# A change to a kernel

A Trainium2 kernel in raw Bass. Each change is traced through the code before it is run; then its result is given, and at the end why.

## The inputs

From the reference program:

~~~python
kernel_name = 'mk_adj_resnorm_d2_adj_r2_8d173a'
~~~

The reference program's inputs, by name, type and shape:

~~~text
x: float32 [64, 128, 256]
adj: int32 [128, 128]
L0_gnn_W_heads: float32 [4, 256, 256]
L0_gnn_a_heads: float32 [4, 512]
L0_gnn_W_out: float32 [1024, 256]
L0_gnn_a_out: float32 [512]
L0_gnn_w1: float32 [256, 256]
L0_gnn_b1: float32 [256]
L0_gnn_w2: float32 [256, 256]
L0_gnn_b2: float32 [256]
L0_gnn_ln_gamma: float32 [256]
L0_gnn_ln_beta: float32 [256]
L1_gnn_Wq: float32 [256, 256]
L1_gnn_bq: float32 [256]
L1_gnn_Wk: float32 [256, 256]
L1_gnn_bk: float32 [256]
L1_gnn_Wv: float32 [256, 256]
L1_gnn_bv: float32 [256]
L1_gnn_Wo: float32 [256, 256]
L1_gnn_bo: float32 [256]
~~~

## The kernel

This version passes the check below. Parts that the changes do not touch are left out, as marked.

~~~python
from contextlib import ExitStack
import concourse.bass as bass
from concourse import mybir
F32 = mybir.dt.float32
F32R = mybir.dt.float32r
BF16 = mybir.dt.bfloat16
I32 = mybir.dt.int32
ALU = mybir.AluOpType
ACT = mybir.ActivationFunctionType
AX = mybir.AxisListType.X
P = 128
F = 256
KC = F // P
G = 2
HA = 4
O1 = HA * F
K1 = O1 // P
HM = 8
DH = F // HM
RT = P // DH
OB = HM // RT
MASKED = -1e11
SLOPE = 0.01
EPS = 1e-5
LAGS = {"X": 0, "A": 1, "B": 2, "D": 3, "C": 4, "E": 5}
LOW = 32
# ... lines 27 to 33 stand in the diff
    ("x1_t", "b7", "D", "x1_t_low"), ("add2_scores", "b4", "B", "leaky2"), ("qk_probs_t_1", "d0", "C", "qk_pt_ready_1"),
    ("q", "b5", "D", "q_ready"), ("mha_t", "b6", "C", "mha_t_low"), ("f_t", "b4", "X", "f_t_low"),
    ("k", "b7", "D", "k_ready"), ("p2_t", "b5", "B", "p2_t_ready"), ("gat_1", "d0", "A", "gat_ready_1"),
    ("gat2", "b4", "B", "gat2_ready"),
]
PLACE = {product: place for product, place, _, _ in PRODUCTS}
class Count:
    def __init__(self, base, step=0, turn=None):
        self.base, self.step, self.turn = base, step, turn
    def first(self, n):
        return self.turn is None and self.base == n
    def plus(self, n):
        return Count(self.base + n, self.step, self.turn)
    def times(self, n):
        return Count(self.base * n, self.step * n, self.turn)
    def half(self):
        return Count(self.base // 2, self.step // 2, self.turn)
    def value(self):
        return self.base if self.turn is None else self.turn * self.step + self.base
def build(nc, x, xT, adj, W_heads, W_headsT, a_heads, W_out, W_outT, a_out, w1, b1, w2, b2, ln_gamma, ln_beta,
          WqT, bq, WkT, bk, WvT, bv, WoT, bo, eye, pick, pick2, out):
    NB = x.shape[0]
    NG = NB // G
# ... lines 57 to 61 left out
    with ExitStack() as ctx:
        def sb(name, shape, dt=F32):
            return ctx.enter_context(nc.sbuf_tensor(name, shape, dt))
# ... lines 65 to 81 left out
        pick2_r = sb("pick2_r", [4, 2, P], F32R)
        ones_r = sb("ones_r", [P, P], F32R)
        colsum = sb("colsum", [P, F + 2])
# ... lines 85 to 95 stand in the diff
        x_t = parts("x_t", [P, KC, G, P])
        f_t = sb("f_t", [LOW + 2 * HA, G, P], F32R)
        add_p = sb("add_p", [P, HA, G, P])
# ... lines 99 to 104 left out
        gat_g = sb("gat_g", [P, G, O1])
        gat_gp = parts("gat_gp", [P, G, K1, P])
# ... lines 107 to 117 left out
        y2 = shared[:, 1024:2048].rearrange("p (a b n) -> p a b n", a=2, b=G)
        gat2_gp = parts("gat2_gp", [P, KC, G, P])
        hid = sb("hid", [P, KC, G, P])
        hid_p = parts("hid_p", [P, KC, G, P])
# ... lines 122 to 135 left out
        q_s = sb("q_s", [P, OB, G, P])
        k_s = sb("k_s", [P, OB, G, P])
        v_s = sb("v_s", [P, G, HM, DH])
        qk_p = sb("qk_p", [P, RT, OB, G, P])
        qk_max = sb("qk_max", [P, RT, OB * G])
        qk_pt = sb("qk_pt", [P, RT, OB, G, P])
        qk_sum = sb("qk_sum", [P, RT, OB * G])
        qk_rec = sb("qk_rec", [P, RT, OB * G])
        mha_t = parts("mha_t", [P, KC, G, P])
        stats2 = sb("stats2", [P, G, 6])
# ... lines 146 to 151 stand in the diff
        stage_s = qk_pt[:].rearrange("p a b c d -> p (a b c d)")
        stage_s2 = out_s[:].rearrange("p a b c -> p (a b c)")
        stage_wt = gat_g[:].rearrange("p b n -> p (b n)").rearrange("p (h oc c) -> p h oc c", h=HA, oc=KC)
        stage_wot = qk_p[:].rearrange("p a b c d -> p (a b c d)").rearrange("p (oc k) -> p oc k", oc=KC)
        ones = y[:, 0, 0:P]
        pick_f = add_p[0:LOW + 2 * HA].rearrange("p h b m -> p (h b) m")
# ... lines 158 to 161 left out
        small_w = [(w1, w1_w), (w2, w2_w), (WqT, wq_w), (WkT, wk_w), (WvT, wv_w), (WoT, wp_w)]
# ... lines 163 to 169 left out
        for name in ("b4", "b5", "b6", "b7"):
            bank[name] = ctx.enter_context(nc.psum_tensor(name, [P, 512], F32))
        def at(product):
            return bank[PLACE[product]]
        by_name = {}
        def sems(names):
            new = {n: ctx.enter_context(nc.semaphore(n)) for n in names.split()}
            by_name.update(new)
            return new
        pe_done = sems("ffn1_done f_t_done qk_scores_done_0 qk_scores_done_1 ffn2_done add_scores_done_0 "
# ... lines 180 to 196 stand in the diff
        prepared = sems("heads_t_landed heads_landed masks_landed out_landed small_landed pool_constants head_scores "
                        "head_scores_copied wf_high wf_parts idents_ready mask_ready wh_high wh_low out_scores "
                        "out_scores_copied wo_high wo_parts ones_ready sums_done b1_ready small_high small_low")
        def flat(t, names):
            return t.rearrange(f"p {names} -> p ({names})")
        block = ctx.enter_context(nc.Block())
        def iterations(eng, body):
            def one(it):
                g = {s: it.plus(-lag) for s, lag in LAGS.items()}
                live = {s for s, c in g.items() if it.turn is not None or 0 <= c.base < NG}
                body(g, live, it)
# ... lines 208 to 215 left out
        def _(sp):
            sp.dma_start(stage_wt, W_headsT).then_inc(prepared["heads_t_landed"], 16)
            for kc in range(KC):
                sp.dma_start(stage_w.rearrange("p (k h o) -> p k h o", k=KC, h=HA)[:, kc],
                             W_heads.rearrange("h (k p) o -> k p h o", k=KC)[kc]).then_inc(prepared["heads_landed"], 16)
            def body(g, live, it):
                if it.first(1):
                    sp.dma_start(stage_wot, W_outT).then_inc(prepared["out_landed"], 16)
                    sp.dma_start(stage_wo[:, :, 0:F], W_out.rearrange("(k p) n -> p k n", p=P))\
                        .then_inc(prepared["out_landed"], 16)
                if it.first(2):
# ... lines 227 to 236 stand in the diff
                    if g["X"].base >= 2:
                        sp.wait_ge(dve_done["x_t_low"], g["X"].plus(-1).value())
                    sp.dma_start(x_in[:, par], xT[:, g["X"].value()]).then_inc(x_landed[par], 16)
                if "B" in live:
                    par = g["B"].base % 2
                    if g["B"].base >= 2:
                        sp.wait_ge(pool_done["xb_ready"], g["B"].plus(-1).value())
# ... lines 244 to 250 stand in the diff
                sp.wait_ge(stored[par], 16 * (NG // 2))
        @block.tensor
        def _(pe):
            def read(product, it):
                ring = [p for p in PRODUCTS if p[1] == PLACE[product]]
                here = [p[0] for p in ring].index(product)
                for back in range(1, 8 * len(ring)):
                    _, _, stage, last_read = ring[(here - back) % len(ring)]
                    before = it.plus((here - back) // len(ring) - LAGS[stage])
                    if it.turn is not None or 0 <= before.base < NG:
                        return by_name[last_read], before.plus(1).value()
# ... lines 262 to 279 left out
            def body(g, live, it):
                X, A, B, D, C, E = [stage in live for stage in "XABDCE"]
                n_x, n_a, n_b, n_d, n_c, n_e = [g[stage].plus(1).value() for stage in "XABDCE"]
# ... lines 283 to 285 left out
                if it.first(2):
                    pe.wait_ge(prepared["wo_parts"], 1)
                    pe.wait_ge(dve_done["gat_ready_0"], 1)
# ... lines 289 to 301 left out
                if A:
                    pe.wait_ge(dve_done["f_t_low"], n_a)
# ... lines 304 to 316 left out
                if C:
                    pe.wait_ge(act_done["q_ready"], n_c)
                    pe.wait_ge(act_done["k_ready"], n_c)
# ... lines 320 to 335 left out
                if E:
                    pe.wait_ge(*read("proj", it))
                    ps = at("proj")
                    pe.wait_ge(act_done["mha_t_high"], n_e)
                    pe.wait_ge(dve_done["mha_t_low"], n_e)
# ... lines 341 to 344 left out
                if D:
                    pe.wait_ge(*read("ffn1", it))
                    ps = at("ffn1")
                    pe.wait_ge(act_done["gat2_high"], n_d)
                    pe.wait_ge(dve_done["gat2_low"], n_d)
                    for fc in range(KC):
                        mm = split_product(ps[:, fc * F:(fc + 1) * F],
                                           chunks(w1_w, lambda t, k: t[:, k, fc * P:(fc + 1) * P]),
                                           chunks(gat2_gp, lambda t, k: t[:, k].rearrange("p b n -> p (b n)")))
                    mm.then_inc(pe_done["ffn1_done"], 1)
# ... lines 355 to 361 stand in the diff
                    mm.then_inc(pe_done[f"wh2_done_{b}"], 1)
                if B:
                    wh2_product(0)
                if C:
# ... lines 366 to 370 left out
                    mm.then_inc(pe_done["v_done"], 1)
                if D:
                    pe.wait_ge(*read("ffn2", it))
                    ps = at("ffn2")
                    pe.wait_ge(dve_done["hid_low"], n_d)
# ... lines 376 to 402 left out
                if A:
                    pe.wait_ge(dve_done["add_norm"], n_a)
# ... lines 405 to 412 left out
                def qk_probs_transposed(half):
                    pe.wait_ge(*read(f"qk_probs_t_{half}", it))
                    ps = at(f"qk_probs_t_{half}")
                    pe.wait_ge(pool_done[f"qk_norm_{half}"], n_c)
# ... lines 417 to 423 left out
                if B:
                    pe.wait_ge(*read("f2_t", it))
                    ps = at("f2_t")
                    pe.wait_ge(dve_done["f2_low"], n_b)
# ... lines 428 to 430 left out
                def gat_product(b):
                    pe.wait_ge(act_done["wh_ready_1"], n_a)
                    pe.wait_ge(act_done["p_t_ready_1"], n_a)
# ... lines 434 to 449 left out
                if D:
                    pe.wait_ge(*read("x1_t", it))
                    ps = at("x1_t")
                    pe.wait_ge(dve_done["x1_ready"], n_d)
# ... lines 454 to 458 left out
                if B:
                    pe.wait_ge(*read("add2_scores", it))
                    ps = at("add2_scores")
                    pe.wait_ge(dve_done["f2_t_ready"], n_b)
# ... lines 463 to 471 left out
                def qk_product(name, w):
                    pe.wait_ge(act_done["x1_t_high"], n_d)
                    pe.wait_ge(dve_done["x1_t_low"], n_d)
                    pe.wait_ge(*read(name, it))
                    ps = at(name)
                    for ob in range(OB):
                        mm = split_product(ps[:, ob * F:(ob + 1) * F],
                                           chunks(w, lambda t, k: t[:, k, ob * P:(ob + 1) * P]),
                                           chunks(x1_t, lambda t, k: t[:, k].rearrange("p b n -> p (b n)")))
                    mm.then_inc(pe_done[f"{name}_done"], 1)
                if D:
                    qk_product("q", wq_w)
                if C:
# ... lines 485 to 491 stand in the diff
                            for r in range(RT):
                                mm = pe.matmul(ps[r * DH:(r + 1) * DH, c:c + P], v_s[:, b, ob * RT + r, :],
                                               qk_pt[:, r, ob, b, :], start=True, stop=True)
                    mm.then_inc(pe_done["mha_t_done"], 1)
                if X:
                    pe.wait_ge(*read("f_t", it))
                    ps = at("f_t")
                    pe.wait_ge(act_done["x_t_high"], n_x)
                    pe.wait_ge(dve_done["x_t_low"], n_x)
# ... lines 501 to 505 left out
                if B:
                    pe.wait_ge(*read("p2_t", it))
                    ps = at("p2_t")
                    pe.wait_ge(dve_done["add2_norm"], n_b)
# ... lines 510 to 514 left out
                if B:
                    pe.wait_ge(*read("gat2", it))
                    ps = at("gat2")
                    pe.wait_ge(act_done["p2_t_ready"], n_b)
# ... lines 519 to 526 left out
        def _(act):
            act.dma_start(a_cols[:], a_heads).then_inc(prepared["heads_t_landed"], 16)
            act.dma_start(adj_s[:], adj).then_inc(prepared["masks_landed"], 16)
            act.dma_start(ident[:], eye).then_inc(prepared["masks_landed"], 16)
            act.dma_start(pick_f, pick).then_inc(prepared["masks_landed"], 16)
# ... lines 532 to 539 stand in the diff
                    for hp in range(HA // 2):
# ... lines 541 to 561 stand in the diff
                    a.then_inc(act_done[f"wh_ready_{b}"], 1)
                if it.first(1):
                    act.wait_ge(prepared["wh_low"], 1)
                if it.first(2):
                    act.wait_ge(prepared["small_landed"], small_all)
                    for i, (_, pair) in enumerate(small_w):
                        act.activation(pair[0][:], small_stage(i), ACT.Copy).then_inc(prepared["small_high"], 1)
                if A:
                    wh_copy(0)
                    wh_copy(1)
                if A:
                    for hp in range(2):
                        act.wait_ge(pe_done[f"p_t_done_{hp}"], n_a)
# ... lines 575 to 577 left out
                def qk_probs_copy(half):
                    act.wait_ge(pe_done[f"qk_probs_t_done_{half}"], n_c)
                    act.activation(qk_pt[:, 2 * half:2 * half + 2].rearrange("p r o b m -> p (r o b m)"),
                                   at(f"qk_probs_t_{half}")[:], ACT.Copy).then_inc(act_done[f"qk_pt_ready_{half}"], 1)
                if C:
                    qk_probs_copy(0)
                if X:
                    par = g["X"].base % 2
                    act.wait_ge(x_landed[par], g["X"].half().plus(1).times(16).value())
                    act.activation(x_t[0][:].rearrange("p k b n -> p (k b n)"), x_in[:, par], ACT.Copy)\
                        .then_inc(act_done["x_t_high"], 1)
                if it.first(0):
                    act.wait_ge(prepared["masks_landed"], 16 * 4)
                    act.activation(ident_r[:], ident[:], ACT.Copy).then_inc(prepared["idents_ready"], 1)
# ... lines 592 to 598 stand in the diff
                if D:
                    act.wait_ge(pe_done["x1_t_done"], n_d)
                    act.activation(x1_t[0][:].rearrange("p k b n -> p (k b n)"), at("x1_t")[:], ACT.Copy)\
                        .then_inc(act_done["x1_t_high"], 1)
                if B:
                    act.wait_ge(pe_done["add2_scores_done"], n_b)
                    act.activation(flat(add2_p[:], "b m"), at("add2_scores")[:, 0:G * P], ACT.Copy, scale=SLOPE)\
                        .then_inc(act_done["slope2"], 1)
                if A:
                    act.wait_ge(pe_done["gat_done_0"], n_a)
                    act.activation(gat_e[:, 0, :], at("gat_0")[:], ACT.Exp, bias=-1.0).then_inc(act_done["gat_exp_0"], 1)
                if it.first(1):
                    act.wait_ge(prepared["out_scores_copied"], 1)
                    act.activation(wo_w[0][:], stage_wo, ACT.Copy).then_inc(prepared["wo_high"], 1)
                if C:
                    qk_probs_copy(1)
                if B:
# ... lines 616 to 621 stand in the diff
                        a = act.activation(dst[:, ob].rearrange("p b n -> p (b n)"), at(name)[:, ob * F:(ob + 1) * F],
                                           ACT.Identity, bias=bias[:, ob:ob + 1])
                    a.then_inc(act_done[f"{name}_ready"], 1)
                if D:
# ... lines 626 to 639 stand in the diff
                        .then_inc(act_done["p2_t_ready"], 1)
                if A:
                    act.wait_ge(pe_done["gat_done_1"], n_a)
                    act.activation(gat_e[:, 1, :], at("gat_1")[:], ACT.Exp, bias=-1.0).then_inc(act_done["gat_exp_1"], 1)
                if B:
                    act.wait_ge(pe_done["gat2_done"], n_b)
                    act.activation(gat2_e.rearrange("p k b n -> p (k b n)"), at("gat2")[:], ACT.Exp,
                                   bias=-1.0).then_inc(act_done["gat2_exp"], 1)
                if B:
                    act.wait_ge(dve_done["gat2_ready"], n_b)
                    act.activation(gat2_gp[0][:], gat2_g, ACT.Copy).then_inc(act_done["gat2_high"], 1)
            iterations(act, body)
        @block.gpsimd
        def _(pool):
            pool.memset(stage_f[:], 0.0).then_inc(prepared["pool_constants"], 1)
# ... lines 655 to 664 stand in the diff
                pool.wait_ge(vare_ready, n)
                pool.tensor_tensor(rstd[:], vare[:], power[:], ALU.pow).then_inc(rstd_ready, 1)
            def body(g, live, it):
                A, D, C, E = ("A" in live), ("D" in live), ("C" in live), ("E" in live)
                n_a, n_d, n_c, n_e = [g[stage].plus(1).value() for stage in "ADCE"]
                if it.first(2):
                    for i, (_, pair) in enumerate(small_w):
                        pool.wait_ge(prepared["small_high"], i + 1)
                        pool.tensor_tensor(pair[1][:], small_stage(i), pair[0][:].bitcast(F32), ALU.subtract)\
                            .then_inc(prepared["small_low"], 1)
                def qk_normalise(half):
                    pool.wait_ge(act_done[f"qk_exp_{half}"], n_c)
                    pool.wait_ge(dve_done[f"qk_rec_ready_{half}"], n_c)
                    t = qk_p[:, 2 * half:2 * half + 2].rearrange("p r o b m -> p (r o b) m")
                    rec = flat(qk_rec[:, 2 * half:2 * half + 2], "r j")
                    pool.tensor_tensor(t, t, rec.unsqueeze(2).broadcast_to([P, 2 * OB * G, P]), ALU.mult)\
                        .then_inc(pool_done[f"qk_norm_{half}"], 1)
                if D:
                    par = g["D"].base % 2
                    pool.wait_ge(xres_landed[par], g["D"].half().plus(1).times(16).value())
                    for b in range(G):
                        p = pool.tensor_tensor(xb[:, b], x_res[:, par, b], beta_r[:], ALU.add)
                    p.then_inc(pool_done["xb_ready"], 1)
                    inverse_deviation(mv[:, :, 1], vare, dve_done["y_mv"], pool_done["vare_ready"], rstd, pool_done["rstd_ready"], n_d)
                if C:
                    qk_normalise(0)
                if D:
                    inverse_deviation(mv1[:, :, 1], vare1, dve_done["y1_mv"], pool_done["vare1_ready"], rstd1,
                                      pool_done["rstd1_ready"], n_d)
                if C:
                    qk_normalise(1)
                if D:
                    par = g["D"].base % 2
                    pool.wait_ge(dve_done["x1_ready"], n_d)
                    for b in range(G):
# ... lines 700 to 717 stand in the diff
                dve.tensor_copy(stage_f[:, :, c:c + 2 * HA].rearrange("p k (t h) -> p k h t", h=HA), scores)\
                    .then_inc(prepared["head_scores_copied"], 1)
            dve.wait_ge(prepared["head_scores_copied"], 2)
            dve.tensor_copy(wf_w[0][:], stage_f[:]).then_inc(prepared["wf_high"], 1)
            dve.wait_ge(prepared["wf_high"], 1)
            dve.tensor_tensor(wf_w[1][:], stage_f[:], wf_w[0][:].bitcast(F32), ALU.subtract)\
                .then_inc(prepared["wf_parts"], 1)
            dve.wait_ge(prepared["masks_landed"], 16 * 4)
            dve.tensor_scalar(mask4[:], adj_s[:].unsqueeze(1).broadcast_to([P, 4, P]), 0, MASKED, ALU.is_le, ALU.mult)\
                .then_inc(prepared["mask_ready"], 1)
            def row_stats(src, stats, ready):
# ... lines 729 to 731 left out
            def mean_variance(mv, stats, ready):
                for b in range(G):
                    d = dve.bn_aggr(mv[:, b], stats[:, b])
                d.then_inc(ready, 1)
            def body(g, live, it):
                X, A, B, D, C, E = [stage in live for stage in "XABDCE"]
                n_x, n_a, n_b, n_d, n_c, n_e = [g[stage].plus(1).value() for stage in "XABDCE"]
                if it.first(1):
                    dve.wait_ge(prepared["idents_ready"], 3)
                if it.first(2):
# ... lines 742 to 746 left out
                    dve.tensor_tensor(b1_c[:], b1_c[:], bank["d1"][:, 512:512 + KC], ALU.subtract).then_inc(prepared["b1_ready"], 1)
                    dve.wait_ge(prepared["b1_ready"], 1)
                if A:
                    for hp in range(HA // 2):
                        dve.wait_ge(act_done[f"slope_{hp}"], n_a)
# ... lines 752 to 754 left out
                if A:
                    dve.wait_ge(dve_done["leaky_1"], n_a)
                    p3 = add_p[:].rearrange("p h b m -> p (h b) m")
                    dve.tensor_reduce(add_max[:], p3, AX, ALU.max).then_inc(dve_done["add_max_ready"], 1)
                if A:
                    p3 = add_p[:].rearrange("p h b m -> p (h b) m")
                    dve.wait_ge(dve_done["add_max_ready"], n_a)
                    dve.tensor_tensor(p3, p3, add_max[:].unsqueeze(2).broadcast_to([P, HA * G, P]), ALU.subtract)\
                        .then_inc(dve_done["add_sub"], 1)
                def qk_less_max(half):
                    dve.wait_ge(pe_done[f"qk_scores_done_{half}"], n_c)
# ... lines 766 to 768 left out
                    dve.wait_ge(dve_done[f"qk_max_{half}"], n_c)
                    dve.tensor_tensor(qk_p[:, 2 * half:2 * half + 2].rearrange("p r o b m -> p (r o b) m"), s3,
                                      mx.unsqueeze(2).broadcast_to([P, 2 * OB * G, P]), ALU.subtract)\
                        .then_inc(dve_done[f"qk_sub_{half}"], 1)
                if C:
                    qk_less_max(0)
                if E:
                    par = g["E"].base % 2
                    dve.wait_ge(pe_done["proj_done"], n_e)
                    dve.wait_ge(pool_done["x1b_ready"], n_e)
                    dve.tensor_tensor(y2[:, par], at("proj")[:].rearrange("p (b n) -> p b n", b=G), x1b[:, par],
                                      ALU.add).then_inc(dve_done["y2_ready"], 1)
# ... lines 781 to 800 stand in the diff
                    dve.wait_ge(pe_done["ffn2_done"], n_d)
                    dve.tensor_tensor(y[:], at("ffn2")[:].rearrange("p (b n) -> p b n", b=G),
                                      b2_r[:].unsqueeze(1).broadcast_to([P, G, F]), ALU.add).then_inc(dve_done["y_ready"], 1)
                    dve.wait_ge(dve_done["y_ready"], n_d)
                    row_stats(y, stats, dve_done["y_stats"])
                    dve.wait_ge(dve_done["y_stats"], n_d)
                if A:
                    dve.wait_ge(dve_done["add_sum_ready"], n_a)
                    dve.reciprocal(add_rec[:], add_sum[:]).then_inc(dve_done["add_rec_ready"], 1)
                if D:
                    mean_variance(mv, stats, dve_done["y_mv"])
                if A:
                    dve.wait_ge(dve_done["add_rec_ready"], n_a)
                    dve.tensor_tensor(p3, p3, add_rec[:].unsqueeze(2).broadcast_to([P, HA * G, P]), ALU.mult)\
                        .then_inc(dve_done["add_norm"], 1)
                def wh2_values(b):
                    dve.wait_ge(pe_done[f"wh2_done_{b}"], n_b)
# ... lines 818 to 821 left out
                def qk_sums(half):
                    dve.wait_ge(act_done[f"qk_exp_{half}"], n_c)
                    t = qk_p[:, 2 * half:2 * half + 2].rearrange("p r o b m -> p (r o b) m")
                    dve.tensor_reduce(flat(qk_sum[:, 2 * half:2 * half + 2], "r j"), t, AX, ALU.add)\
                        .then_inc(dve_done[f"qk_sum_ready_{half}"], 1)
                    dve.wait_ge(dve_done[f"qk_sum_ready_{half}"], n_c)
                    dve.reciprocal(flat(qk_rec[:, 2 * half:2 * half + 2], "r j"), flat(qk_sum[:, 2 * half:2 * half + 2], "r j"))\
                        .then_inc(dve_done[f"qk_rec_ready_{half}"], 1)
                if C:
                    qk_sums(0)
                if D:
                    dve.wait_ge(pool_done["rstd_ready"], n_d)
                    for b in range(G):
                        d = dve.scalar_tensor_tensor(out=y[:, b], in0=y[:, b], scalar=mv[:, b, 0:1], in1=gamma_r[:],
                                                     op0=ALU.subtract, op1=ALU.mult)
                    d.then_inc(dve_done["y_scaled"], 1)
                    dve.wait_ge(dve_done["y_scaled"], n_d)
                    for b in range(G):
                        d = dve.scalar_tensor_tensor(out=y[:, b], in0=y[:, b], scalar=rstd[:, b:b + 1], in1=xb[:, b],
                                                     op0=ALU.mult, op1=ALU.add)
                    d.then_inc(dve_done["y_added"], 1)
                    dve.wait_ge(dve_done["y_added"], n_d)
                    row_stats(y, stats1, dve_done["y1_stats"])
                    dve.wait_ge(dve_done["y1_stats"], n_d)
                if B:
# ... lines 847 to 864 stand in the diff
                        d = dve.tensor_scalar(x1[:, b], y[:, b], mv1[:, b, 0:1], rstd1[:, b:b + 1],
                                              ALU.subtract, ALU.mult)
                    d.then_inc(dve_done["x1_ready"], 1)
                if B:
                    dve.wait_ge(pe_done["f2_t_done"], n_b)
                    dve.tensor_copy(flat(f2_t[:], "b n"), at("f2_t")[0:4, 0:G * P]).then_inc(dve_done["f2_t_ready"], 1)
                if D:
                    dve.wait_ge(act_done["x1_t_high"], n_d)
                    dve.tensor_tensor(flat(x1_t[1][:], "k b n"), at("x1_t")[:], flat(x1_t[0][:], "k b n").bitcast(F32),
                                      ALU.subtract).then_inc(dve_done["x1_t_low"], 1)
                if X:
                    dve.wait_ge(act_done["x_t_high"], n_x)
                    dve.tensor_tensor(flat(x_t[1][:], "k b n"), x_in[:, g["X"].base % 2], flat(x_t[0][:], "k b n").bitcast(F32),
                                      ALU.subtract).then_inc(dve_done["x_t_low"], 1)
                if B:
                    dve.wait_ge(act_done["slope2"], n_b)
                    p2 = flat(add2_p[:], "b m")
                    dve.tensor_tensor(p2, at("add2_scores")[:, 0:G * P], p2, ALU.max).then_inc(dve_done["leaky2"], 1)
                    dve.wait_ge(dve_done["leaky2"], n_b)
                    dve.tensor_reduce(add2_max[:], add2_p[:], AX, ALU.max).then_inc(dve_done["add2_max_ready"], 1)
# ... lines 885 to 906 stand in the diff
                    dve.wait_ge(prepared["out_scores"], 1)
                    dve.tensor_copy(stage_wo[:, :, F:F + 2], bank["b5"][:, 0:2 * K1].rearrange("p (k t) -> p k t", k=K1))\
                        .then_inc(prepared["out_scores_copied"], 1)
                    dve.wait_ge(prepared["wo_high"], 1)
                    dve.tensor_tensor(wo_w[1][:], stage_wo, wo_w[0][:].bitcast(F32), ALU.subtract)\
                        .then_inc(prepared["wo_parts"], 1)
                if B:
                    dve.wait_ge(act_done["add2_exp"], n_b)
                    dve.tensor_reduce(add2_sum[:], add2_p[:], AX, ALU.add).then_inc(dve_done["add2_sum_ready"], 1)
                    dve.wait_ge(dve_done["add2_sum_ready"], n_b)
                    dve.reciprocal(add2_rec[:], add2_sum[:]).then_inc(dve_done["add2_rec_ready"], 1)
                    dve.wait_ge(dve_done["add2_rec_ready"], n_b)
                    dve.tensor_tensor(add2_p[:], add2_p[:], add2_rec[:].unsqueeze(2).broadcast_to([P, G, P]),
                                      ALU.mult).then_inc(dve_done["add2_norm"], 1)
                if X:
                    dve.wait_ge(act_done["f_t_high"], n_x)
                    low = flat(f_t[LOW:LOW + 2 * HA], "b n")
                    dve.tensor_tensor(low, at("f_t")[LOW:LOW + 2 * HA, 0:G * P], low.bitcast(F32), ALU.subtract)\
# ... lines 925 to 934 stand in the diff
                                             in1=at("gat2")[:], op0=ALU.min, op1=ALU.max).then_inc(dve_done["gat2_ready"], 1)
                if B:
                    dve.wait_ge(act_done["gat2_high"], n_b)
                    dve.tensor_tensor(flat(gat2_gp[1][:], "k b n"), flat(gat2_g, "k b n"),
                                      flat(gat2_gp[0][:], "k b n").bitcast(F32), ALU.subtract).then_inc(dve_done["gat2_low"], 1)
            iterations(dve, body)
def kernel(x, adj, L0_gnn_W_heads, L0_gnn_a_heads, L0_gnn_W_out, L0_gnn_a_out, L0_gnn_w1, L0_gnn_b1, L0_gnn_w2,
           L0_gnn_b2, L0_gnn_ln_gamma, L0_gnn_ln_beta, L1_gnn_Wq, L1_gnn_bq, L1_gnn_Wk, L1_gnn_bk, L1_gnn_Wv,
           L1_gnn_bv, L1_gnn_Wo, L1_gnn_bo):
    import numpy as np
# ... lines 945 to 952 left out
    def columns(v):
        return np.asarray(v).reshape(-1, P).T
    x_t = np.asarray(x).reshape(-1, G, P, KC, P).transpose(4, 0, 3, 1, 2).reshape(P, -1, KC * G * P)
    w_heads_t = np.asarray(L0_gnn_W_heads).reshape(HA, F, KC, P).transpose(3, 0, 2, 1)
    arrays = {
        "x": x, "xT": x_t, "adj": adj, "W_heads": L0_gnn_W_heads, "W_headsT": w_heads_t,
        "a_heads": np.asarray(L0_gnn_a_heads).reshape(HA, 2, KC, P).transpose(3, 0, 2, 1), "W_out": L0_gnn_W_out,
        "W_outT": np.asarray(L0_gnn_W_out).reshape(K1 * P, KC, P).transpose(2, 1, 0),
# ... lines 961 to 967 stand in the diff
    feeds, args = {}, {}
    for name, a in arrays.items():
        a = np.ascontiguousarray(a)
        feeds[f"in_{name}"] = a
        args[name] = nc.dram_tensor(f"in_{name}", a.shape, mybir.dt.from_np(a.dtype), kind="ExternalInput").ap()
    out = nc.dram_tensor("out_x", tuple(np.shape(x)), F32, kind="ExternalOutput").ap()
    build(nc, out=out, **args)
    return run_bass_kernel_spmd(nc, [feeds], core_ids=[0]).results[0]["out_x"]
~~~

## The check

Each version is built for the chip and then run in the instruction-level simulator with its race detector on. The run must end, and the outputs must be finite and agree with the reference within bounds. A version can fail by a data race, a semaphore race, a deadlock, NaN or inf, wrong values, a read of memory that it has not written, or a refusal by the build. The simulator fills memory that was never written with NaN and refuses most reads of bytes that still belong to an earlier tile. The race detector takes semaphore waits and drains, with what follows from them, as order. Queue order serves between TensorE's matmuls and transposes, except in the row-tile case below; on another engine it does not order a compute instruction's write after an earlier compute instruction's read, whatever the distance. It also counts as data races, when nothing orders them, two engines on one PSUM bank and 32-partition quadrant, reads included; two matmuls from different row tiles of one tiling mode into one bank and quadrant; and two Pool instructions in which different Q7 cores both read or both write the same 16 partitions, the cores being counted from each operand's start partition. A wait on an engine's compute instruction covers its earlier compute instructions. Most reads of SBUF or PSUM bytes last written under another tensor's name are refused, padding included.

## Change 1, to the kernel above

~~~diff
--- before.py
+++ after.py
@@ -27,7 +27,7 @@
 PRODUCTS = [
     ("add_scores_0", "b5", "A", "leaky_0"), ("add_scores_1", "b6", "A", "leaky_1"),
     ("qk_scores_0", "d0", "C", "qk_sub_0"), ("qk_scores_1", "d1", "C", "qk_sub_1"), ("proj", "b4", "E", "y2_ready"),
-    ("ffn1", "b7", "D", "hid_ready"), ("wh2_0", "b5", "B", "wh2_ready_0"), ("v", "b6", "C", "v_ready"),
+    ("ffn1", "b7", "D", "hid_high"), ("wh2_0", "b5", "B", "wh2_ready_0"), ("v", "b6", "C", "v_ready"),
     ("ffn2", "b4", "D", "y_ready"), ("wh2_1", "b7", "B", "wh2_ready_1"), ("wh_0", "d0", "A", "wh_ready_0"),
     ("wh_1", "d1", "A", "wh_ready_1"), ("p_t_0", "b5", "A", "p_t_ready_0"), ("p_t_1", "b6", "A", "p_t_ready_1"),
     ("qk_probs_t_0", "d0", "C", "qk_pt_ready_0"), ("f2_t", "b4", "B", "f2_t_ready"), ("gat_0", "d1", "A", "gat_ready_0"),
@@ -85,11 +85,11 @@
         gamma_r = sb("gamma_r", [P, F])
         beta_r = sb("beta_r", [P, F])
         b2_r = sb("b2_r", [P, F])
-        bv_r = sb("bv_r", [P, F])
         bo_r = sb("bo_r", [P, F])
         b1_c = sb("b1_c", [P, KC])
         bq_c = sb("bq_c", [P, OB])
         bk_c = sb("bk_c", [P, OB])
+        bv_c = sb("bv_c", [P, OB])
         eps = sb("eps", [P, G])
         power = sb("power", [P, G])
         x_in = sb("x_in", [P, 2, KC * G * P])
@@ -146,6 +146,9 @@
         mv2 = sb("mv2", [P, 2, G, 2])
         vare2 = sb("vare2", [P, G])
         rstd2 = sb("rstd2", [P, G])
+        zero = sb("zero", [P, G])
+        minus_mean2 = sb("minus_mean2", [P, G])
+        shift2 = sb("shift2", [P, G])
         out_s = sb("out_s", [P, 2, G, F])
         stage_w = wh[:].rearrange("p b n -> p (b n)")
         stage_wo = shared[:].rearrange("p (k n) -> p k n", k=K1)
@@ -180,17 +183,18 @@
                     "add_scores_done_1 wh2_done_0 wh2_done_1 wh_done_0 wh_done_1 f2_t_done add2_scores_done "
                     "p2_t_done qk_probs_t_done_0 qk_probs_t_done_1 p_t_done_0 p_t_done_1 x1_t_done gat2_done "
                     "gat_done_0 gat_done_1 q_done k_done mha_t_done v_done proj_done")
-        act_done = sems("x_t_high hid_ready f_t_high qk_exp_0 qk_exp_1 add_exp wh_ready_0 wh_ready_1 add2_exp "
+        act_done = sems("x_t_high hid_ready hid_high f_t_high qk_exp_0 qk_exp_1 add_exp wh_ready_0 wh_ready_1 add2_exp "
                      "p2_t_ready qk_pt_ready_0 qk_pt_ready_1 p_t_ready_0 p_t_ready_1 x1_t_high gat2_exp gat2_high "
-                     "slope_0 slope_1 slope2 gat_exp_0 gat_exp_1 q_ready k_ready mha_t_high")
-        dve_done = sems("x_t_low hid_high hid_low f_t_low qk_max_0 qk_max_1 qk_sub_0 qk_sub_1 y_ready y_stats y_mv "
+                     "slope_0 slope_1 slope2 gat_exp_0 gat_exp_1 q_ready k_ready mha_t_high v_ready gat_high_0 out_ready")
+        dve_done = sems("x_t_low hid_low f_t_low qk_max_0 qk_max_1 qk_sub_0 qk_sub_1 y_ready y_stats y_mv "
                      "leaky_0 leaky_1 add_max_ready add_sub y_scaled y_added y1_stats y1_mv wh2_ready_0 wh2_ready_1 "
                      "f2_high f2_low add_sum_ready add_rec_ready add_norm x1_ready f2_t_ready leaky2 "
                      "add2_max_ready add2_sub add2_sum_ready add2_rec_ready add2_norm x1_t_low gat2_ready "
-                     "gat2_low qk_sum_ready_0 qk_sum_ready_1 qk_rec_ready_0 qk_rec_ready_1 gat_ready_0 gat_ready_1 gat_high_0 "
-                     "gat_high_1 mha_t_low v_ready y2_ready y2_stats y2_mv out_ready")
-        pool_done = sems("xb_ready vare_ready rstd_ready vare1_ready rstd1_ready vare2_ready rstd2_ready x1b_ready "
+                     "gat2_low qk_sum_ready_0 qk_sum_ready_1 qk_rec_ready_0 qk_rec_ready_1 gat_ready_0 gat_ready_1 "
+                     "gat_high_1 mha_t_low y2_ready y2_stats y2_mv")
+        pool_done = sems("xb_ready vare_ready rstd_ready vare1_ready rstd1_ready vare2_ready rstd2_ready shift2_ready minus_mean2 x1b_ready "
                       "gat_low_0 gat_low_1 qk_norm_0 qk_norm_1")
+        gat_high = [act_done["gat_high_0"], dve_done["gat_high_1"]]
         x_landed = [ctx.enter_context(nc.semaphore(f"x_landed_{i}")) for i in range(2)]
         xres_landed = [ctx.enter_context(nc.semaphore(f"xres_landed_{i}")) for i in range(2)]
         stored = [ctx.enter_context(nc.semaphore(f"stored_{i}")) for i in range(2)]
@@ -227,10 +231,10 @@
                     for i, (w, _) in enumerate(small_w):
                         sp.dma_start(small_stage(i), w.rearrange("(k p) n -> p k n", p=P))\
                             .then_inc(prepared["small_landed"], 16)
-                    for dst, src in ((gamma_r, ln_gamma), (beta_r, ln_beta), (b2_r, b2), (bv_r, bv), (bo_r, bo)):
+                    for dst, src in ((gamma_r, ln_gamma), (beta_r, ln_beta), (b2_r, b2), (bo_r, bo)):
                         sp.dma_start(dst[:], src.rearrange("(a o) -> a o", a=1).broadcast_to([P, F]))\
                             .then_inc(prepared["small_landed"], 16)
-                    for dst, src in ((b1_c, b1), (bq_c, bq), (bk_c, bk)):
+                    for dst, src in ((b1_c, b1), (bq_c, bq), (bk_c, bk), (bv_c, bv)):
                         sp.dma_start(dst[:], src).then_inc(prepared["small_landed"], 16)
                 if "X" in live:
                     par = g["X"].base % 2
@@ -244,7 +248,7 @@
                     sp.dma_start(x_res[:, par], x_groups[:, g["B"].value()]).then_inc(xres_landed[par], 16)
                 if "E" in live:
                     par = g["E"].base % 2
-                    sp.wait_ge(dve_done["out_ready"], g["E"].plus(1).value())
+                    sp.wait_ge(act_done["out_ready"], g["E"].plus(1).value())
                     sp.dma_start(out_groups[:, g["E"].value()], out_s[:, par]).then_inc(stored[par], 16)
             iterations(sp, body)
             for par in range(2):
@@ -355,7 +359,7 @@
                 def wh2_product(b):
                     pe.wait_ge(*read(f"wh2_{b}", it))
                     ps = at(f"wh2_{b}")
-                    pe.wait_ge(dve_done[f"gat_high_{b}"], n_b)
+                    pe.wait_ge(gat_high[b], n_b)
                     pe.wait_ge(pool_done[f"gat_low_{b}"], n_b)
                     mm = split_product(ps[:, 0:F + 2], [[t[:, b, k, :] for k in range(K1)] for t in gat_gp],
                                        [[t[:, k, :] for k in range(K1)] for t in wo_w])
@@ -485,7 +489,7 @@
                     pe.wait_ge(*read("mha_t", it))
                     ps = at("mha_t")
                     pe.wait_ge(act_done["qk_pt_ready_1"], n_c)
-                    pe.wait_ge(dve_done["v_ready"], n_c)
+                    pe.wait_ge(act_done["v_ready"], n_c)
                     for ob in range(OB):
                         for b in range(G):
                             c = (ob * G + b) * P
@@ -532,8 +536,8 @@
             act.dma_start(pick2_f[:], pick2).then_inc(prepared["masks_landed"], 16)
             act.dma_start(ao_cols[:], a_out).then_inc(prepared["out_landed"], 16)
             def body(g, live, it):
-                X, A, B, D, C = [stage in live for stage in "XABDC"]
-                n_x, n_a, n_b, n_d, n_c = [g[stage].plus(1).value() for stage in "XABDC"]
+                X, A, B, D, C, E = [stage in live for stage in "XABDCE"]
+                n_x, n_a, n_b, n_d, n_c, n_e = [g[stage].plus(1).value() for stage in "XABDCE"]
                 if it.first(3):
                     act.wait_ge(prepared["b1_ready"], 1)
                 if A:
@@ -541,21 +545,31 @@
                         act.wait_ge(pe_done[f"add_scores_done_{hp}"], n_a)
                         act.activation(flat(add_p[:, 2 * hp:2 * hp + 2], "h b m"), at(f"add_scores_{hp}")[:], ACT.Copy,
                                        scale=SLOPE).then_inc(act_done[f"slope_{hp}"], 1)
+                if A:
+                    act.wait_ge(dve_done["add_sub"], n_a)
+                    t = add_p[:].rearrange("p h b m -> p (h b m)")
+                    act.activation(t, t, ACT.Exp).then_inc(act_done["add_exp"], 1)
                 if D:
                     act.wait_ge(pe_done["ffn1_done"], n_d)
                     for fc in range(KC):
                         a = act.activation(hid[:, fc].rearrange("p b n -> p (b n)"), at("ffn1")[:, fc * F:(fc + 1) * F],
                                            ACT.Relu, bias=b1_c[:, fc:fc + 1])
                     a.then_inc(act_done["hid_ready"], 1)
-                if A:
-                    act.wait_ge(dve_done["add_sub"], n_a)
-                    t = add_p[:].rearrange("p h b m -> p (h b m)")
-                    act.activation(t, t, ACT.Exp).then_inc(act_done["add_exp"], 1)
-                if C:
-                    for half in range(2):
-                        act.wait_ge(dve_done[f"qk_sub_{half}"], n_c)
-                        t = qk_p[:, 2 * half:2 * half + 2].rearrange("p r o b m -> p (r o b m)")
-                        act.activation(t, t, ACT.Exp, scale=float(DH) ** -0.5).then_inc(act_done[f"qk_exp_{half}"], 1)
+                    for fc in range(KC):
+                        a = act.activation(hid_p[0][:, fc].rearrange("p b n -> p (b n)"), at("ffn1")[:, fc * F:(fc + 1) * F],
+                                           ACT.Relu, bias=b1_c[:, fc:fc + 1])
+                    a.then_inc(act_done["hid_high"], 1)
+                def qk_exp(half):
+                    act.wait_ge(dve_done[f"qk_sub_{half}"], n_c)
+                    t = qk_p[:, 2 * half:2 * half + 2].rearrange("p r o b m -> p (r o b m)")
+                    act.activation(t, t, ACT.Exp, scale=float(DH) ** -0.5).then_inc(act_done[f"qk_exp_{half}"], 1)
+                if C:
+                    qk_exp(0)
+                if C:
+                    act.wait_ge(pe_done["v_done"], n_c)
+                    act.activation(v_s[:].rearrange("p b h d -> p (b h d)"), at("v")[:], ACT.Copy)\
+                        .then_inc(act_done["v_ready"], 1)
+                    qk_exp(1)
                 def wh_copy(b):
                     act.wait_ge(pe_done[f"wh_done_{b}"], n_a)
                     a = act.activation(wh[:, b, :], at(f"wh_{b}")[:], ACT.Copy, bias=1.0)
@@ -592,7 +606,7 @@
                     act.activation(ident_b[:], ident[:], ACT.Copy).then_inc(prepared["idents_ready"], 1)
                     act.activation(pick_r[:], pick_f, ACT.Copy).then_inc(prepared["idents_ready"], 1)
                     act.activation(pick2_r[:], pick2_f[:], ACT.Copy).then_inc(prepared["idents_ready"], 1)
-                    act.wait_ge(prepared["pool_constants"], 4)
+                    act.wait_ge(prepared["pool_constants"], 5)
                     act.activation(ones_r[:], ones, ACT.Copy).then_inc(prepared["idents_ready"], 1)
                     act.wait_ge(prepared["heads_landed"], 16 * KC)
                     act.activation(flat(wh_w[0][:], "k n"), stage_w, ACT.Copy).then_inc(prepared["wh_high"], 1)
@@ -616,6 +630,9 @@
                     act.wait_ge(dve_done["add2_sub"], n_b)
                     t = add2_p[:].rearrange("p b m -> p (b m)")
                     act.activation(t, t, ACT.Exp).then_inc(act_done["add2_exp"], 1)
+                if A:
+                    act.wait_ge(dve_done["gat_ready_0"], n_a)
+                    act.activation(flat(gat_gp[0][:, 0], "k n"), gat_g[:, 0], ACT.Copy).then_inc(act_done["gat_high_0"], 1)
                 def add_bias(name, dst, bias):
                     act.wait_ge(pe_done[f"{name}_done"], n_d)
                     for ob in range(OB):
@@ -626,14 +643,25 @@
                     add_bias("q", q_s, bq_c)
                 if C:
                     act.wait_ge(pe_done["mha_t_done"], n_c)
-                    act.activation(mha_t[0][:].rearrange("p k b n -> p (k b n)"), at("mha_t")[:], ACT.Copy)\
-                        .then_inc(act_done["mha_t_high"], 1)
+                    for ob in range(OB):
+                        a = act.activation(mha_t[0][:, ob].rearrange("p b n -> p (b n)"), at("mha_t")[:, ob * F:(ob + 1) * F],
+                                           ACT.Identity, bias=bv_c[:, ob:ob + 1])
+                    a.then_inc(act_done["mha_t_high"], 1)
                 if X:
                     act.wait_ge(pe_done["f_t_done"], n_x)
                     act.activation(f_t[:].rearrange("p b n -> p (b n)"), at("f_t")[0:LOW + 2 * HA, 0:G * P], ACT.Copy)\
                         .then_inc(act_done["f_t_high"], 1)
                 if D:
                     add_bias("k", k_s, bk_c)
+                if E:
+                    par = g["E"].base % 2
+                    act.wait_ge(pool_done["shift2_ready"], n_e)
+                    if g["E"].base >= 2:
+                        act.wait_ge(stored[par], g["E"].half().times(16).value())
+                    for b in range(G):
+                        a = act.activation(out_s[:, par, b], y2[:, par, b], ACT.Identity, bias=shift2[:, b:b + 1],
+                                           scale=rstd2[:, b:b + 1])
+                    a.then_inc(act_done["out_ready"], 1)
                 if B:
                     act.wait_ge(pe_done["p2_t_done"], n_b)
                     act.activation(add2_pt[:].rearrange("p b n -> p (b n)"), at("p2_t")[:, 0:G * P], ACT.Copy)\
@@ -655,10 +683,11 @@
             pool.memset(ones, 1.0).then_inc(prepared["pool_constants"], 1)
             pool.memset(power[:], -0.5).then_inc(prepared["pool_constants"], 1)
             pool.memset(eps[:], EPS).then_inc(prepared["pool_constants"], 1)
+            pool.memset(zero[:], 0.0).then_inc(prepared["pool_constants"], 1)
             pool.wait_ge(prepared["wh_high"], 1)
             pool.tensor_tensor(flat(wh_w[1][:], "k n"), stage_w, flat(wh_w[0][:], "k n").bitcast(F32), ALU.subtract)\
                 .then_inc(prepared["wh_low"], 1)
-            pool.wait_ge(prepared["pool_constants"], 4)
+            pool.wait_ge(prepared["pool_constants"], 5)
             def inverse_deviation(var, vare, var_ready, vare_ready, rstd, rstd_ready, n):
                 pool.wait_ge(var_ready, n)
                 pool.tensor_tensor(vare[:], var, eps[:], ALU.add).then_inc(vare_ready, 1)
@@ -700,18 +729,25 @@
                         p = pool.tensor_tensor(x1b[:, par, b], x1[:, b], bo_r[:], ALU.add)
                     p.then_inc(pool_done["x1b_ready"], 1)
                 if E:
+                    if g["E"].base >= 1:
+                        pool.wait_ge(act_done["out_ready"], g["E"].value())
                     inverse_deviation(mv2[:, g["E"].base % 2, :, 1], vare2, dve_done["y2_mv"], pool_done["vare2_ready"],
                                       rstd2, pool_done["rstd2_ready"], n_e)
-                if A:
-                    for b in range(G):
-                        pool.wait_ge(dve_done[f"gat_high_{b}"], n_a)
+                    pool.tensor_tensor(minus_mean2[:], zero[:], mv2[:, g["E"].base % 2, :, 0], ALU.subtract)\
+                        .then_inc(pool_done["minus_mean2"], 1)
+                    pool.wait_ge(pool_done["minus_mean2"], n_e)
+                    pool.wait_ge(pool_done["rstd2_ready"], n_e)
+                    pool.tensor_tensor(shift2[:], minus_mean2[:], rstd2[:], ALU.mult).then_inc(pool_done["shift2_ready"], 1)
+                if A:
+                    for b in range(G):
+                        pool.wait_ge(gat_high[b], n_a)
                         pool.tensor_tensor(gat_gp[1][:, b].rearrange("p k n -> p (k n)"), gat_g[:, b, :],
                                            gat_gp[0][:, b].rearrange("p k n -> p (k n)").bitcast(F32), ALU.subtract)\
                             .then_inc(pool_done[f"gat_low_{b}"], 1)
             iterations(pool, body)
         @block.vector
         def _(dve):
-            dve.wait_ge(prepared["pool_constants"], 4)
+            dve.wait_ge(prepared["pool_constants"], 5)
             dve.wait_ge(prepared["head_scores"], 1)
             scores = bank["b7"][:, 0:KC * HA * 2].rearrange("p (k h t) -> p k h t", k=KC, h=HA)
             for c in (0, LOW):
@@ -781,20 +817,13 @@
                     dve.wait_ge(dve_done["y2_ready"], n_e)
                     row_stats(y2[:, par], stats2, dve_done["y2_stats"])
                 if D:
-                    dve.wait_ge(act_done["hid_ready"], n_d)
-                    dve.tensor_copy(hid_p[0][:], hid[:]).then_inc(dve_done["hid_high"], 1)
-                    dve.wait_ge(dve_done["hid_high"], n_d)
+                    dve.wait_ge(act_done["hid_high"], n_d)
                     dve.tensor_tensor(flat(hid_p[1][:], "k b n"), flat(hid[:], "k b n"),
                                       flat(hid_p[0][:], "k b n").bitcast(F32), ALU.subtract).then_inc(dve_done["hid_low"], 1)
                 if A:
                     dve.wait_ge(act_done["add_exp"], n_a)
                     p3 = add_p[:].rearrange("p h b m -> p (h b) m")
                     dve.tensor_reduce(add_sum[:], p3, AX, ALU.add).then_inc(dve_done["add_sum_ready"], 1)
-                if C:
-                    dve.wait_ge(pe_done["v_done"], n_c)
-                    dve.tensor_tensor(v_s[:], at("v")[:].rearrange("p (b h d) -> p b h d", b=G, h=HM),
-                                      bv_r[:].rearrange("p (h d) -> p h d", h=HM).unsqueeze(1)
-                                      .broadcast_to([P, G, HM, DH]), ALU.add).then_inc(dve_done["v_ready"], 1)
                 if C:
                     qk_less_max(1)
                 if D:
@@ -847,18 +876,18 @@
                     wh2_values(1)
                 if D:
                     mean_variance(mv1, stats1, dve_done["y1_mv"])
-                if E:
-                    dve.wait_ge(dve_done["y2_stats"], n_e)
-                if C:
-                    qk_sums(1)
-                if E:
-                    mean_variance(mv2[:, g["E"].base % 2], stats2, dve_done["y2_mv"])
                 if B:
                     dve.wait_ge(dve_done["wh2_ready_1"], n_b)
                     dve.tensor_copy(f2[:, :, 0:2].bitcast(F32R), wh2[:, :, F:F + 2]).then_inc(dve_done["f2_high"], 1)
                     dve.wait_ge(dve_done["f2_high"], n_b)
                     dve.tensor_tensor(f2[:, :, 2:4], wh2[:, :, F:F + 2], f2[:, :, 0:2], ALU.subtract)\
                         .then_inc(dve_done["f2_low"], 1)
+                if E:
+                    dve.wait_ge(dve_done["y2_stats"], n_e)
+                if C:
+                    qk_sums(1)
+                if E:
+                    mean_variance(mv2[:, g["E"].base % 2], stats2, dve_done["y2_mv"])
                 if D:
                     dve.wait_ge(pool_done["rstd1_ready"], n_d)
                     for b in range(G):
@@ -885,22 +914,10 @@
                     dve.wait_ge(dve_done["add2_max_ready"], n_b)
                     dve.tensor_tensor(add2_p[:], add2_p[:], add2_max[:].unsqueeze(2).broadcast_to([P, G, P]),
                                       ALU.subtract).then_inc(dve_done["add2_sub"], 1)
-                if E:
-                    par = g["E"].base % 2
-                    dve.wait_ge(pool_done["rstd2_ready"], n_e)
-                    if g["E"].base >= 2:
-                        dve.wait_ge(stored[par], g["E"].half().times(16).value())
-                    for b in range(G):
-                        d = dve.tensor_scalar(out_s[:, par, b], y2[:, par, b], mv2[:, par, b, 0:1], rstd2[:, b:b + 1],
-                                              ALU.subtract, ALU.mult)
-                    d.then_inc(dve_done["out_ready"], 1)
                 def gat(b):
                     dve.wait_ge(act_done[f"gat_exp_{b}"], n_a)
                     dve.scalar_tensor_tensor(out=gat_g[:, b], in0=gat_e[:, b], scalar=1.0, in1=at(f"gat_{b}")[:],
                                              op0=ALU.min, op1=ALU.max).then_inc(dve_done[f"gat_ready_{b}"], 1)
-                    dve.wait_ge(dve_done[f"gat_ready_{b}"], n_a)
-                    dve.tensor_copy(flat(gat_gp[0][:, b], "k n"), gat_g[:, b])\
-                        .then_inc(dve_done[f"gat_high_{b}"], 1)
                 if A:
                     gat(0)
                 if it.first(1):
@@ -925,10 +942,15 @@
                         .then_inc(dve_done["f_t_low"], 1)
                 if C:
                     dve.wait_ge(act_done["mha_t_high"], n_c)
-                    dve.tensor_tensor(flat(mha_t[1][:], "k b n"), at("mha_t")[:], flat(mha_t[0][:], "k b n").bitcast(F32),
-                                      ALU.subtract).then_inc(dve_done["mha_t_low"], 1)
+                    for ob in range(OB):
+                        d = dve.scalar_tensor_tensor(out=flat(mha_t[1][:, ob], "b n"), in0=at("mha_t")[:, ob * F:(ob + 1) * F],
+                                                     scalar=bv_c[:, ob:ob + 1], in1=flat(mha_t[0][:, ob], "b n").bitcast(F32),
+                                                     op0=ALU.add, op1=ALU.subtract)
+                    d.then_inc(dve_done["mha_t_low"], 1)
                 if A:
                     gat(1)
+                    dve.wait_ge(dve_done["gat_ready_1"], n_a)
+                    dve.tensor_copy(flat(gat_gp[0][:, 1], "k n"), gat_g[:, 1]).then_inc(dve_done["gat_high_1"], 1)
                 if B:
                     dve.wait_ge(act_done["gat2_exp"], n_b)
                     dve.scalar_tensor_tensor(out=flat(gat2_g, "k b n"), in0=flat(gat2_e, "k b n"), scalar=1.0,
@@ -961,7 +983,7 @@
         "a_out": np.asarray(L0_gnn_a_out).reshape(2, KC, P).transpose(2, 1, 0), "w1": L0_gnn_w1, "b1": columns(L0_gnn_b1), "w2": L0_gnn_w2, "b2": L0_gnn_b2,
         "ln_gamma": L0_gnn_ln_gamma, "ln_beta": L0_gnn_ln_beta,
         "WqT": np.asarray(L1_gnn_Wq).T, "bq": columns(L1_gnn_bq), "WkT": np.asarray(L1_gnn_Wk).T, "bk": columns(L1_gnn_bk),
-        "WvT": np.asarray(L1_gnn_Wv).T, "bv": L1_gnn_bv, "WoT": np.asarray(L1_gnn_Wo).T, "bo": L1_gnn_bo,
+        "WvT": np.asarray(L1_gnn_Wv).T, "bv": columns(L1_gnn_bv), "WoT": np.asarray(L1_gnn_Wo).T, "bo": L1_gnn_bo,
         "eye": np.eye(P, dtype=np.float32), "pick": pick, "pick2": pick2,
     }
     nc = bacc.Bacc("TRN2", target_bir_lowering=False, num_devices=1)
~~~

### Trace

1. The hunks in order.
- `PRODUCTS`: the last read of `ffn1` (bank b7) becomes `hid_high`.
- Tensors: `bv_r` goes; `bv_c`, `zero`, `minus_mean2` and `shift2`, each [P,2], come.
- Semaphores: `hid_high`, `v_ready`, `gat_high_0` and `out_ready` move to ScalarE; `shift2_ready` and `minus_mean2` are new; the list `gat_high` mixes the two engines.
- SP: bias loads are regrouped; the store waits on ScalarE's `out_ready`.
- PE: `wh2` waits on `gat_high[b]`, `mha_t` on ScalarE's `v_ready`.
- ScalarE: `add_exp` moves before `hid`; `hid_p[0]`, the `v` copy, `gat_high_0`, the `mha_t` bias and `out_s` are added.
- Pool: a fifth constant; `minus_mean2` and `shift2`; a wait on `out_ready`.
- VectorE: copies and the `v` and `out` blocks go; f2 moves ahead of `qk_sums(1)`; `mha_t_low` adds the bias.
- Host: `bv` becomes `columns(bv)`.

2. Counts and shapes. `small_landed` had 6 + 5 + 3 = 14 DMAs and now has 6 + 4 + 4 = 14, so the unseen `small_all` keeps its value. `columns` gives [128,2], matching `bv_c` [P,OB] with OB = 8/(128/32) = 2. `pool_constants` gets 5 increments, and the three printed waits say 5. The fifth memset precedes Pool's wait on `wh_high`, so ScalarE's wait for 5 makes no cycle. Storage shrinks: 1024 bytes leave and four 8-byte tensors come.

3. FFN. Who guards `hid_p[0]`? ScalarE waits `ffn1_done` ≥ n_d. PE issues ffn1 of group d after ffn2 of d−1, which waited `hid_low`. PE's reads and VectorE's read of the old halves are therefore covered. VectorE waits only `hid_high`; `hid_ready` is an earlier ScalarE instruction, and the wait covers it. Both ScalarE reads of b7 precede `hid_high`, and the next b7 product waits for that name through `read`. This closes.

4. Value bias. Does moving the bias past attention keep the values? The qk rows are multiplied by the reciprocal of their sum before the transpose, so each row sums to 1 and the bias adds unchanged. In `mha_t`, partition r·32+d and block ob hold feature (ob·4+r)·32+d = ob·128+p. `bv_c[p,ob]` is bv[ob·128+p]. The low part is (psum + bias) − high, with one PSUM tensor, one SBUF tensor and a pointer scalar, which the Trainium skill's PSUM page allows. Values agree.
`bv_c` lands before ScalarE's `small_landed` wait at iteration 2; VectorE reads it after `mha_t_high`. The new `v_s` write waits `v_done`, which follows the previous `mha_t` on PE. Bank b6 is released by `v_ready`, now ScalarE's.

5. `gat_high_0`. ScalarE waits `gat_ready_0`, which follows `gat_exp_0` and `gat_done_0`. PE issues gat_0 after both wh2 products of the previous group, and wh2_0 had waited `gat_low_0`. Old reads of `gat_gp[0][:,0]` by PE and Pool are thus complete. VectorE's next `gat_g[:,0]` write waits the next `gat_exp_0`, which ScalarE issues after the previous `gat_high_0`; the wait covers that read. For half 1, the copy keeps its `gat_ready_1` wait. The list index picks the right engine for PE and Pool.

6. Output path. `out_s` = y2·rstd2 + (0 − mean)·rstd2, the same value as before. ScalarE takes pointer scale and bias legally, as the Trainium skill's ScalarE page says. Pool waits `minus_mean2` and `rstd2_ready` before `shift2`, and ScalarE waits `shift2_ready`, so all inputs are written.
Are the single buffers safe? For e = 0 no wait is needed. For e = 1 Pool waits `out_ready` ≥ 1, for e = 7 ≥ 7: ScalarE has finished group e−1, and it had waited `shift2_ready`. This covers `vare2`, `rstd2`, `minus_mean2` and `shift2`, including Pool's own earlier reads.
`out_s` keeps the `stored[par]` wait. Its staging use for small weights is read by ScalarE and Pool at iteration 2, and Pool's `shift2_ready` at iteration 5 follows those reads.

7. Waits that left with VectorE's output block: `rstd2_ready` and `stored`. Does VectorE now overwrite `y2[:,par]` or `mv2[:,par]` too soon? For group e at iteration e+5 it waits `proj_done`; PE's proj waited `mha_t_high` of e, issued by ScalarE at e+4. The output activation of e−2 was issued at e+3, earlier on ScalarE, after `shift2_ready` of e−2. So ScalarE's `y2` read and Pool's two `mv2` reads are covered. At the tail, e = NG−1, the chain needs only C and E and still holds although D is dead.

8. `stats2` is single: can row stats of e overwrite it under `mean_variance` of e−1? That read is on the same engine, so queue order does not serve. PE's proj also waits `dve_done["mha_t_low"]` for e, issued by VectorE at iteration e+4 after that `mean_variance`. `proj_done` therefore covers it, also in the last iteration.

9. Cycles. ScalarE runs slopes, `add_exp`, hid, `qk_exp(0)`, v, `qk_exp(1)`. VectorE's `add_sub` needs only slopes; its hid_low, `add_sum` and `qk_less_max(1)` follow the first two. PE reaches v before ffn2, so `v_done` does not need `hid_low`.
Later, `gat_high_0` needs `gat(0)`, whose earlier VectorE waits name ScalarE work already issued (`x1_t_high`, `x_t_high`, `slope2`, `gat_exp_0`). At iteration 1, `out_scores_copied` comes after `gat(0)` on VectorE; `wo_high` precedes `gat_high_0`.
ScalarE's output wait needs Pool's E block, which needs `x1_ready`, `y2_mv` and the previous `out_ready`; none lies behind it. No cycle.

10. f2 moves ahead with its own `wh2_ready_1` and `f2_high` waits; `y2_stats` still stands before its `mean_variance`. Pool's order (norm 0, vare1, norm 1, x1b) still meets VectorE's order: `y1_mv`, `qk_sums(1)`, x1.

11. The rolled-loop setup is left out. The printed guard `base >= 2` for `stored` is kept, and `base >= 1` is weaker, so any trip meeting the first also gets the new wait. The name `minus_mean2` serves both a tensor and a semaphore; whether the builder minds is not shown, and the Trainium skill does not say.

12. No fault was found. The riskiest new access is the rewriting of the single `rstd2` and `shift2` while ScalarE may read them; `pool.wait_ge(act_done["out_ready"], g["E"].value())` closes it. For the parity buffers, the `mha_t_high` wait before proj does so. The forecast is a pass, with the shared name as the small remaining doubt.

Verdict before the run: it passes the check (chance of passing: 88 in 100).

### Result

The version passed the check.

## Why change 1 passed

A near version failed with a data race:

~~~text
RaceCondition: Single-core race (core 0)
WRITE(rstd2) without proper synchronization with prior op READ(rstd2) which is Activation instruction #1136, but this WRITE is only synchronized with Activation instructions through #1135.
Prior Instruction I-4145 : ACT Activation wait:S[stored_0]>=240 out=[dt.float32@out_s_set:[[1024, 128], [1, 256]]] in=[dt.float32@shared_set+1024:[[2064, 128], [1, 256]], dt.float32@shift2_set:[[2, 128], [1, 1]], dt.float32@rstd2_set:[[2, 128], [1, 1]], 0] func=ActivationFunctionType.Identity 
[cut]
~~~

From that version to this one:

~~~diff
--- before.py
+++ after.py
@@ -730,4 +730,6 @@
                     p.then_inc(pool_done["x1b_ready"], 1)
                 if E:
+                    if g["E"].base >= 1:
+                        pool.wait_ge(act_done["out_ready"], g["E"].value())
                     inverse_deviation(mv2[:, g["E"].base % 2, :, 1], vare2, dve_done["y2_mv"], pool_done["vare2_ready"],
                                       rstd2, pool_done["rstd2_ready"], n_e)
~~~

The output activation now runs on ScalarE and reads `rstd2` and `shift2`. Each is a single buffer that Pool rewrites for the next group. The line `pool.wait_ge(act_done["out_ready"], g["E"].value())` makes Pool wait until the previous group's activation has finished.

The near version lacked that wait. Its message names the pair: a write of `rstd2`, which in the code only Pool makes, against Activation instruction #1136, synchronized only through #1135. The printed `stored_0` wait at 240 means half 15, so group 30, and the write is likely group 31's.

Most groups were covered indirectly. With D live, Pool's `x1_ready` goes back through ffn1 to `gat2_high`, which ScalarE issues after the previous output. With only C live, `qk_sums(1)` waits `qk_exp_1` before `y2_mv`. For the last group both are dead. What remains is `proj` waiting `mha_t_high`, whose activation immediately precedes the output activation there, likely #1135.

The deciding rule, from the stated check and the message, is that a wait on an engine's compute instruction covers its earlier compute instructions, not the next one. In the kernel before the change, VectorE read `rstd2`, and VectorE's later `mha_t_low`, which `proj` waits for, covered that read.

On a chip. No chip run of this version is shown, and a pass in the simulator leaves that open.

The trace in hindsight. The forecast was right. Step 6 decided it: it took `rstd2` and `shift2` as single buffers and closed them with the `out_ready` wait, and step 12 named the same access. Step 6 checked e = 0, 1 and 7 but did not notice that the final group is where the wait is indispensable.

The pass settles step 11's doubt about the builder: the name `minus_mean2` may serve a tensor and a semaphore. Step 11 rested on the left-out rolled-loop code, and step 6's remark on staging in `out_s` on the left-out `small_stage`.

To carry over. When a reader moves to another engine, recheck every single-buffered operand's rewrite on the last pipeline trip, where dead stages remove the waits that ordered it indirectly.
